# Decoder layer with attention, a recurrence, layer norms and routed experts

A Trainium2 kernel in raw Bass, and a series of changes to it. Each change is traced through the code, then its result is given.

The kernel handles the batch in pairs of sequences. A prologue of 64 steps runs attention, the recurrence and the expert routing for pair 0. A loop then interleaves pair `b + 1`'s steps with the expert slots of pair `b`, and a tail runs the last pair's experts. PE does the matmuls and transposes into eight PSUM tensors (`up_ps`, `down_ps` and `bank`), ACT and DVE evacuate them and do most of the elementwise work, GPSIMD forms low weight parts and root terms, and SP moves data. Each engine has its own instruction stream, and counted semaphores, with thresholds scaled by the pair or expert index, order the handovers of buffers and banks.

## The inputs

The reference program's inputs, by name, type and shape:

~~~text
x: float32 [16, 128, 256]
ctx_1024: float32 [16, 128, 256]
L0_attn_wq: float32 [16, 256, 16]
L0_attn_bq: float32 [16, 1, 16]
L0_attn_wk: float32 [16, 256, 16]
L0_attn_bk: float32 [16, 1, 16]
L0_attn_wv: float32 [16, 256, 16]
L0_attn_bv: float32 [16, 1, 16]
L0_attn_wo: float32 [256, 256]
L0_attn_bo: float32 [256]
L0_xattn_w: float32 [256]
L0_xattn_u: float32 [256]
L0_ffn_Wg: float32 [8, 256]
L0_ffn_W1: float32 [8, 256, 1024]
L0_ffn_b1: float32 [8, 1024]
L0_ffn_W2: float32 [8, 1024, 256]
L0_ffn_b2: float32 [8, 256]
~~~

## The kernel

This version passes the check below. Parts that the changes do not touch are left out, as marked.

~~~python
from contextlib import ExitStack
import concourse.bass as bass
from concourse import mybir
F32 = mybir.dt.float32
F32R = mybir.dt.float32r
F16 = mybir.dt.float16
BF16 = mybir.dt.bfloat16
ALU = mybir.AluOpType
ACT = mybir.ActivationFunctionType
AX_X = mybir.AxisListType.X
P = 128
EPS = 1e-5
def decoder_layer(nc, x, ctx_in, wq, wk, wv, wo, cols, bv, bo, wg, w1, b1, w2, b2, out):
    B, S, D = x.shape
    E, _, F = w1.shape
    H = 16
    DH = D // H
    C = D // P
    HC = H // C
    HQ = HC // 2
    FC = F // P
    G = FC // 2
    PAIR = 2
    NPAIR = B // PAIR
    TOK = PAIR * S
    BOTH = 2 * TOK
    VW = DH + 1
    QUADS = PAIR * C * 2
    UNITS = PAIR * C
    SLOTS = 2 * G
    RING = 4
    PW = C * F // G
    assert S == P and C == 2 and DH == 16 and BOTH == 512 and NPAIR * PAIR == B
    assert SLOTS * E > ROUTE_STEP[-1] and E % 2 == 0
    with ExitStack() as ctx:
        def sb(name, shape, dt=F32):
            return ctx.enter_context(nc.sbuf_tensor(name, shape, dt))
        def sem(name):
            return ctx.enter_context(nc.semaphore(name))
# ... lines 40 to 88 left out
        y1t = sb("y1t", [P, C, PAIR, S])
        ctx_t = sb("ctx_t", [P, C, PAIR, S])
        exp_k = sb("exp_k", [P, C, PAIR, S])
        exp_uk = sb("exp_uk", [P, C, PAIR, S])
        inc_a = sb("inc_a", [P, C, PAIR, S])
        inc_b = sb("inc_b", [P, C, PAIR, S])
        x2 = sb("x2", [P, PAIR, D])
        next_hi = sb("next_hi", [P, C, TOK], F32R)
        next_lo = sb("next_lo", [P, C, TOK], F32R)
        x2t_hi = sb("x2t_hi", [P, C, TOK], F32R)
        x2t_lo = sb("x2t_lo", [P, C, TOK], F32R)
        logits = sb("logits", [P, PAIR, E])
        route_exps = sb("route_exps", [P, PAIR, E])
        route_max = sb("route_max", [P, PAIR])
        route_sum = sb("route_sum", [P, PAIR])
        route_inv = sb("route_inv", [P, PAIR])
        next_gate = sb("next_gate", [P, PAIR, E])
        gate = sb("gate", [P, PAIR, E])
        w1_raw = sb("w1_raw", [P, 2, C * F])
        w2_raw = sb("w2_raw", [P, 2, C * F])
        w1_hi = sb("w1_hi", [P, C * F], F32R)
        w1_lo = sb("w1_lo", [P, C * F], F32R)
        w2_hi = sb("w2_hi", [P, C * F], F32R)
        w2_lo = sb("w2_lo", [P, C * F], F32R)
        h_all = sb("h_all", [P, RING, BOTH])
        h_hi = sb("h_hi", [P, G, BOTH], F32R)
        h_lo = sb("h_lo", [P, G, BOTH], F32R)
        acc = sb("acc", [P, PAIR, D])
        projections = w2_raw[:, 1].rearrange("p (i c d) -> p i c d", i=4, c=C)
        w1h = w1_hi[:].rearrange("p (c f) -> p c f", c=C)
        w1l = w1_lo[:].rearrange("p (c f) -> p c f", c=C)
        w2h = w2_hi[:].rearrange("p (c d) -> p c d", c=FC)
        w2l = w2_lo[:].rearrange("p (c d) -> p c d", c=FC)
        gt_hi = xt_hi[:].rearrange("p c n -> p (c n)")[0:E, 0:TOK]
        gt_lo = xt_lo[:].rearrange("p c n -> p (c n)")[0:E, 0:TOK]
        logits_t = exp_uk[:].rearrange("p c j t -> p (c j t)")[:, 0:TOK]
        scan_a, scan_b = inc_a, inc_b
        mix = exp_k[:]
        up_ps = [ctx.enter_context(nc.psum_tensor(f"up_ps{i}", [P, BOTH], F32)) for i in range(2)]
        down_ps = [ctx.enter_context(nc.psum_tensor(f"down_ps{i}", [P, 512], F32)) for i in range(2)]
        bank = [ctx.enter_context(nc.psum_tensor(f"bank{i}", [P, 512], F32)) for i in range(4)]
        def group(w, g):
            return w.rearrange("p (c f) -> p c f", c=C)[:, :, g * F // G:(g + 1) * F // G]
        def by_chunk(t):
            return t[:].rearrange("p (c n) -> p c n", c=C)
        def by_head(t):
            return t[:].rearrange("p (h t) -> p h t", h=HQ)
        def by_tile(t):
            return t[:].rearrange("p (j d) -> p j d", j=PAIR)
        def by_cjt(t):
            return t[:].rearrange("p (c j t) -> p c j t", c=C, j=PAIR)
# ... lines 140 to 227 left out
        CONSTS = 8
        def first(p):
            return isinstance(p, int) and p == 0
# ... lines 231 to 233 left out
            def load_pair(p):
                sp.wait_ge(xt_ps, p)
                sp.wait_ge(x_bo_ready, p)
                sp.dma_start(x_in[:], x[bass.ds(PAIR * p, PAIR)].rearrange("j s d -> s j d")).then_inc(x_loaded, 16)
                sp.wait_ge(ctx_t_ps, p)
                sp.dma_start(ctx_sb[:], ctx_in[bass.ds(PAIR * p, PAIR)].rearrange("j s d -> s j d")).then_inc(ctx_loaded, 16)
            def load_w1(e, n, parity, reused=True):
                if reused:
                    sp.wait_ge(w1_ready, G * (n - 1))
                w = w1[e] if isinstance(e, int) else w1[bass.ds(e, 1)].rearrange("a r f -> (a r) f")
                sp.dma_start(w1_raw[:, parity].rearrange("p (c f) -> p c f", c=C), w.rearrange("(c p) f -> p c f", p=P))\
                    .then_inc(w1_loaded[parity], 16)
            def load_w2(e, n, parity, reused=True):
                if reused:
                    sp.wait_ge(w2_ready, G * (n - 1))
                w = w2[e] if isinstance(e, int) else w2[bass.ds(e, 1)].rearrange("a r d -> (a r) d")
                sp.dma_start(w2_raw[:, parity].rearrange("p (c d) -> p c d", c=FC), w.rearrange("(c p) d -> p c d", p=P))\
                    .then_inc(w2_loaded[parity], 16)
            def store(b):
                sp.wait_ge(out_ready, b + 1)
                sp.dma_start(out[bass.ds(PAIR * b, PAIR)].rearrange("j s d -> s j d"), acc[:]).then_inc(stored, 16)
                sp.wait_ge(stored, 16 * (b + 1))
                sp.sem_inc(acc_free, 1)
# ... lines 257 to 275 left out
            def load_weights(b):
                for e in range(E):
                    load_w1((e + 2) % E, b * E + (e + 2), e % 2)
                    load_w2((e + 2) % E, b * E + (e + 2), e % 2)
# ... lines 280 to 291 left out
        def _(pe):
            def product(ps, hi, lo, rhs_hi, rhs_lo, first=True, last=True):
                nc.tensor.matmul(ps, hi, rhs_hi, start=first, stop=False)
                nc.tensor.matmul(ps, hi, rhs_lo, start=False, stop=False)
                return nc.tensor.matmul(ps, lo, rhs_hi, start=False, stop=last)
            def project(ps, which, c):
                for kc in range(C):
                    cols = slice(c * P, (c + 1) * P)
                    mm = product(ps, proj_hi[:, which, kc, cols], proj_lo[:, which, kc, cols],
                                 xt_hi[:, kc, :], xt_lo[:, kc, :], kc == 0, kc == C - 1)
                return mm
            def project_rows(ps, which, j):
                for kc in range(C):
                    rows = slice(j * S, (j + 1) * S)
                    mm = product(ps, xt_hi[:, kc, rows], xt_lo[:, kc, rows],
                                 proj_hi[:, which, kc, :], proj_lo[:, which, kc, :], kc == 0, kc == C - 1)
                return mm
            def turn(dst, src):
                for c in range(C):
                    for j in range(PAIR):
                        mm = nc.tensor.transpose(dst[:, c, j * S:(j + 1) * S], src[:, j, c * P:(c + 1) * P], ident[:])
                return mm
# ... lines 314 to 326 left out
            def turn_probs(p, u):
                if u == 0 and not first(p):
                    pe.wait_ge(x2_ready, p)
                for i in range(2):
                    g = 2 * u + i
                    pe.wait_ge(probs_ready, QUADS * p + (g + 1))
                    for h in range(HQ):
                        mm = nc.tensor.transpose(by_head(bank[2 + i])[:, h, :], probs[:, u % 2, i, h, :], ident[:])
                    mm.then_inc(pt_ps, 1)
            def weigh_values(p, u):
                c, j = divmod(u, PAIR)
# ... lines 338 to 341 left out
                for i in range(2):
                    pe.wait_ge(pt_ready, QUADS * p + (2 * u + i + 1))
                    for h in range(HQ):
# ... lines 345 to 352 left out
                        mm = nc.tensor.matmul(ps, lo, v_mid[:, j, head, :], start=False, stop=True)
                    mm.then_inc(pv_ps, 1)
            def attend(p, s):
                if s == X_STEP:
                    pe.wait_ge(x_loaded, 16 * (p + 1))
                    turn(by_chunk(bank[0]), x_in).then_inc(xt_ps, 1)
                if s == QK_STEP:
                    if first(p):
                        pe.wait_ge(proj_ready, 2)
                    else:
                        pe.wait_ge(ctx_t_ready, p)
                    pe.wait_ge(xt_ready, p + 1)
                    project(by_chunk(bank[1])[:, 0, :], 0, 0)
                    project(by_chunk(bank[1])[:, 1, :], 0, 1).then_inc(q_ps, 1)
                    project(by_chunk(bank[2])[:, 0, :], 1, 0)
                    project(by_chunk(bank[2])[:, 1, :], 1, 1).then_inc(k_ps, 1)
                if s == V_STEP:
                    if first(p):
                        pe.wait_ge(proj_ready, 4)
                    else:
                        pe.wait_ge(y1_sum, p)
                    project_rows(by_tile(bank[3])[:, 0, :], 2, 0)
                    project_rows(by_tile(bank[3])[:, 1, :], 2, 1).then_inc(v_ps, 1)
                if s == SCORE_STEP[0]:
                    pe.wait_ge(q_ready, p + 1)
                    if not first(p):
                        pe.wait_ge(exps_ready, p)
                for u in range(UNITS):
                    if s == SCORE_STEP[u]:
                        scores(p, u)
                    if s == TURN_STEP[u]:
                        turn_probs(p, u)
                    if s == VALUE_STEP[u]:
                        weigh_values(p, u)
                if s == ATT_STEP:
                    pe.wait_ge(att_ready, UNITS * (p + 1))
                    turn(by_chunk(bank[2]), att).then_inc(att_t_ps, 1)
                if s == WO_STEP:
                    pe.wait_ge(att_t_ready, p + 1)
                    project_rows(by_tile(bank[3])[:, 0, :], 3, 0)
                    project_rows(by_tile(bank[3])[:, 1, :], 3, 1).then_inc(wo_ps, 1)
                if s == CTX_STEP:
                    pe.wait_ge(ctx_loaded, 16 * (p + 1))
                    turn(by_chunk(bank[1]), ctx_sb).then_inc(ctx_t_ps, 1)
                if s == Y1_STEP:
                    pe.wait_ge(y1_ready, p + 1)
                    turn(by_chunk(bank[0]), y1).then_inc(y1t_ps, 1)
                if s == BACK_STEP:
                    pe.wait_ge(mix_ready, p + 1)
                    for j in range(PAIR):
                        for c in range(C):
                            mm = nc.tensor.transpose(by_tile(bank[2])[:, j, c * P:(c + 1) * P], mix[:, c, j, :], ident[:])
                    mm.then_inc(x2_ps, 1)
            def route(b, part):
                if part == 0:
                    pe.wait_ge(x2_ready, b + 1)
                    for c in range(C):
                        for t in range(PAIR):
                            mm = nc.tensor.transpose(bank[c][:, t * S:(t + 1) * S], x2[:, t, c * P:(c + 1) * P], ident[:])
                        mm.then_inc(x2t_ps, 1)
                if part == 1:
                    if first(b):
                        pe.wait_ge(dve_setup, DVE_SETUP)
                    pe.wait_ge(x2t_ready, C * (b + 1))
                    for kc in range(C):
                        mm = product(bank[2][:, 0:TOK], wg_hi[:, kc, :], wg_lo[:, kc, :],
                                     next_hi[:, kc, :], next_lo[:, kc, :], kc == 0, kc == C - 1)
                    mm.then_inc(logits_t_ps, 1)
                if part == 2:
                    pe.wait_ge(logits_t_ready, b + 1)
                    for t in range(PAIR):
                        mm = nc.tensor.transpose(bank[3][:, t * P:(t + 1) * P], logits_t[:, t * S:(t + 1) * S], ident[:])
                    mm.then_inc(logits_ps, 1)
                if part == 4:
                    pe.wait_ge(gate_ready, b + 1)
                    for t in range(PAIR):
                        mm = nc.tensor.transpose(bank[2][0:E, t * S:(t + 1) * S], next_gate[:, t, :], ident[:])
                    mm.then_inc(gate_t_ps, 1)
                if part == 5:
                    pe.wait_ge(gate_t_ready, b + 1)
                    for t in range(PAIR):
                        rows = slice(t * S, (t + 1) * S)
                        mm = product(by_tile(bank[0])[:, t, :], gt_hi[:, rows], gt_lo[:, rows], b2_hi[:], b2_lo[:])
                    mm.then_inc(b2_ps, 1)
            def up(n, g):
                pe.wait_ge(w1_ready, G * n + (g + 1))
                if g >= 2:
                    pe.wait_ge(gelu_done, G * n + (g - 1))
                for k in range(2):
                    cols = slice((2 * g + k) * P, (2 * g + k + 1) * P)
                    for kc in range(C):
                        mm = product(up_ps[g % 2][:, k * TOK:(k + 1) * TOK], w1h[:, kc, cols], w1l[:, kc, cols],
                                     x2t_hi[:, kc, :], x2t_lo[:, kc, :], kc == 0, kc == C - 1)
                mm.then_inc(up_done, 1)
            def down(n, g):
                pe.wait_ge(w2_ready, G * n + (g + 1))
                pe.wait_ge(h_ready, G * n + (g + 1))
                for k in range(2):
                    c = 2 * g + k
                    for t in range(PAIR):
                        cols = slice(k * TOK + t * S, k * TOK + (t + 1) * S)
                        mm = product(down_ps[t][:, 0:D], h_hi[:, g, cols], h_lo[:, g, cols],
                                     w2h[:, c, :], w2l[:, c, :], c == 0, c == FC - 1)
                        if c == FC - 1:
                            mm.then_inc(down_done, 1)
            def expert(n, g):
                if g < G:
                    up(n, g)
                else:
                    down(n, g - G)
            pe.wait_ge(masks_made, MASKS)
            for s in ALL_STEPS:
                attend(0, s)
                if s in ROUTE_STEP:
                    route(0, ROUTE_STEP.index(s))
            with pe.Fori(0, NPAIR - 1) as b:
                pe.wait_ge(x2t_moved, b * 2 + 2)
                for e in range(E):
                    for g in range(SLOTS):
                        s = e * SLOTS + g
                        expert(b * E + e, g)
                        if s == X_STEP:
                            pe.wait_ge(x2_biased, b + 1)
                        attend(b + 1, s)
                        if s in ROUTE_STEP:
                            route(b + 1, ROUTE_STEP.index(s))
            pe.wait_ge(x2t_moved, 2 * NPAIR)
            with pe.Fori(0, E) as e:
                for g in range(SLOTS):
                    expert(e + (NPAIR - 1) * E, g)
        @block.scalar
        def _(act):
            def attend(p, s):
                if s == X_STEP:
                    act.wait_ge(xt_ps, p + 1)
                    nc.scalar.activation(xt_hi[:], by_chunk(bank[0]), ACT.Copy).then_inc(xt_hi_ready, 1)
                if s == QK_STEP:
                    act.wait_ge(q_ps, p + 1)
                    for dst in (q_all, q_hi):
                        for c in range(C):
                            a = nc.scalar.activation(dst[:, c, :], by_chunk(bank[1])[:, c, :], ACT.Identity,
                                                     bias=bq_scaled[:, c:c + 1], scale=DH ** -0.5)
                    a.then_inc(q_hi_ready, 1)
                    act.wait_ge(k_ps, p + 1)
                    for dst in (k_both[:, 0], k_hi):
                        for c in range(C):
                            a = nc.scalar.activation(dst[:, c, :], by_chunk(bank[2])[:, c, :], ACT.Identity,
                                                     bias=bqk[:, 1, c:c + 1])
                    a.then_inc(k_hi_ready, 1)
                for u in range(UNITS):
                    if s == EXP_STEP[u]:
                        for i in range(2):
                            act.wait_ge(shifted, QUADS * p + (2 * u + i + 1))
                            nc.scalar.activation(probs[:, u % 2, i], probs[:, u % 2, i], ACT.Exp).then_inc(probs_ready, 1)
                    if s == TURN_STEP[u]:
                        for i in range(2):
                            g = 2 * u + i
                            act.wait_ge(pt_ps, QUADS * p + (g + 1))
                            if u > 0:
                                act.wait_ge(pv_ps, QUADS * p + (g - 1))
                            nc.scalar.activation(pt_hi[:, i], by_head(bank[2 + i]), ACT.Copy).then_inc(pt_hi_ready, 1)
                if s == ATT_STEP:
                    act.wait_ge(att_t_ps, p + 1)
                    nc.scalar.activation(xt_hi[:], by_chunk(bank[2]), ACT.Copy).then_inc(att_hi_ready, 1)
                if s == CTX_STEP:
                    act.wait_ge(ctx_t_ps, p + 1)
                    nc.scalar.activation(ctx_t[:], by_cjt(bank[1]), ACT.Copy).then_inc(ctx_t_ready, 1)
                if s == XEXP_STEP:
                    act.wait_ge(y1t_ps, p + 1)
                    k = by_cjt(bank[0])
                    nc.scalar.activation(exp_k[:], k, ACT.Exp)
                    nc.scalar.activation(inc_b[:, :, :, 2:S], k[:, :, :, 1:S - 1], ACT.Exp, scale=-1.0)
                    for c in range(C):
                        nc.scalar.activation(exp_uk[:, c], k[:, c], ACT.Exp, bias=wu[:, 1, c:c + 1])
                    a = nc.scalar.activation(y1t[:], k, ACT.Copy)
                    a.then_inc(exps_ready, 1)
            def route(b, part):
                if part == 0:
                    for c in range(C):
                        act.wait_ge(x2t_ps, C * b + (c + 1))
                        nc.scalar.activation(next_hi[:, c, :], bank[c][:, 0:TOK], ACT.Copy).then_inc(x2t_hi_ready, 1)
                if part == 1:
                    act.wait_ge(logits_t_ps, b + 1)
                    nc.scalar.activation(logits_t, bank[2][:, 0:TOK], ACT.Copy).then_inc(logits_t_ready, 1)
                if part == 3:
                    act.wait_ge(route_step, 4 * b + 2)
                    nc.scalar.activation(route_exps[:], logits[:], ACT.Exp).then_inc(route_exp, 1)
                if part == 4:
                    act.wait_ge(gate_t_ps, b + 1)
                    nc.scalar.activation(gt_hi, bank[2][0:E, 0:TOK], ACT.Copy).then_inc(gate_hi_ready, 1)
            def hidden_hi(n, g):
                act.wait_ge(gelu_done, G * n + (g + 1))
                nc.scalar.activation(h_hi[:, g, :], h_all[:, g, :], ACT.Copy).then_inc(h_hi_ready, 1)
            def hidden(n, e, g):
                act.wait_ge(up_done, G * n + (g + 1))
                for k in range(2):
                    bias = (b1_all[:, e * FC + 2 * g + k:e * FC + 2 * g + k + 1] if isinstance(e, int)
                            else b1_all[:, bass.ds(e * FC + (2 * g + k), 1)])
                    a = nc.scalar.activation(h_all[:, g, k * TOK:(k + 1) * TOK], up_ps[g % 2][:, k * TOK:(k + 1) * TOK],
                                             ACT.Gelu_apprx_tanh, bias=bias)
                a.then_inc(gelu_done, 1)
                if g > 0:
                    hidden_hi(n, g - 1)
                if g == G - 1:
                    hidden_hi(n, g)
            def move():
                nc.scalar.activation(x2t_hi[:], next_hi[:].bitcast(F32), ACT.Copy).then_inc(x2t_moved, 1)
            def split_projection(i):
                nc.scalar.activation(proj_hi[:, i], projections[:, i], ACT.Copy).then_inc(proj_hi_ready, 1)
            act.wait_ge(proj_loaded, 16 * 4)
            split_projection(0)
            split_projection(1)
            attend(0, X_STEP)
            split_projection(2)
            split_projection(3)
            act.wait_ge(consts_loaded, 16 * CONSTS)
            nc.scalar.activation(bq_scaled[:], bqk[:, 0, :], ACT.Copy, scale=DH ** -0.5).then_inc(act_setup, 1)
            nc.scalar.activation(b2_hi[:], b2_raw[:], ACT.Copy).then_inc(act_setup, 1)
            act.wait_ge(dve_setup, 1)
            nc.scalar.activation(wg_hi[:, :, 0:E], wg_raw[:], ACT.Copy).then_inc(act_setup, 1)
            act.wait_ge(act_setup, 3)
            for s in ALL_STEPS[X_STEP + 1:]:
                attend(0, s)
                if s == V_STEP:
                    nc.scalar.activation(decay[:, 0, :], wu[:, 0, :], ACT.Exp, scale=-1.0)
                    nc.scalar.activation(decay[:, 1, :], wu[:, 0, :], ACT.Exp).then_inc(decay_ready, 1)
                if s in ROUTE_STEP:
                    route(0, ROUTE_STEP.index(s))
                if s == MOVE_STEP:
                    move()
            with act.Fori(0, NPAIR - 1) as b:
                for e in range(E):
                    for g in range(SLOTS):
                        s = e * SLOTS + g
                        if g < G:
                            hidden(b * E + e, e, g)
                        attend(b + 1, s)
                        if s in ROUTE_STEP:
                            route(b + 1, ROUTE_STEP.index(s))
                        if s == MOVE_STEP:
                            move()
            nc.scalar.activation(spare[:, 4:5], spare[:, 3:4], ACT.Gelu_apprx_tanh)
            with act.Fori(0, E) as e:
                for g in range(G):
                    hidden(e + (NPAIR - 1) * E, e, g)
        @block.vector
        def _(dve):
            def low(dst, src, hi):
                return nc.vector.tensor_tensor(dst, src, hi.bitcast(F32), ALU.subtract)
            def moments_of(src, which, step, base):
                tiles = len(src)
                for j in range(tiles):
                    i = nc.vector.bn_stats(stats[:, j, :], src[j])
                i.then_inc(step, 1)
                dve.wait_ge(step, 2 * base + 1)
                nc.vector.tensor_copy(spare[:, which:which + 1], stats[:, 0, 1:2])
                for j in range(tiles):
                    i = nc.vector.bn_aggr(moments[:, which, j, :], stats[:, j, :])
                i.then_inc(step, 1)
            def norm(src, dst, which, rstd_done, base):
                dve.wait_ge(rstd_done, base + 1)
                for j in range(len(src)):
                    i = nc.vector.tensor_scalar(dst[j], src[j], moments[:, which, j, 0:1], rstd[:, which, j:j + 1],
                                                ALU.subtract, ALU.mult)
                return i
# ... lines 618 to 627 left out
            def heads(t):
                return t[:].rearrange("p j (h e) -> p j h e", h=H)
            def attend(p, s):
                if s == X_STEP:
                    dve.wait_ge(xt_hi_ready, p + 1)
                    low(xt_lo[:], by_chunk(bank[0]), xt_hi[:]).then_inc(xt_ready, 1)
                if s == QK_STEP + 1:
                    dve.wait_ge(q_hi_ready, p + 1)
# ... lines 636 to 656 left out
                for u in range(UNITS):
                    c, j = divmod(u, PAIR)
                    if s == SCORE_STEP[u]:
# ... lines 660 to 664 left out
                        for i in range(2):
# ... lines 666 to 669 left out
                            nc.vector.tensor_tensor(probs[:, u % 2, i], by_head(bank[i]),
                                                    neg_max[:, g, :].rearrange("p (h a) -> p h a", a=1).to_broadcast([P, HQ, S]),
                                                    ALU.add).then_inc(shifted, 1)
                    if s == TURN_STEP[u]:
                        for i in range(2):
# ... lines 675 to 678 left out
                    if s == VALUE_STEP[u]:
                        dve.wait_ge(pv_ps, QUADS * p + (2 * u + 2))
                        rows = bank[u % 2][:, 0:HC * VW].rearrange("p (h e) -> p h e", h=HC)
                        nc.vector.reciprocal(inv_sum[:, u, :], rows[:, :, DH]).then_inc(inv_ready, 1)
                        dve.wait_ge(inv_ready, UNITS * p + (u + 1))
                        nc.vector.tensor_tensor(att[:, j, c * P:(c + 1) * P].rearrange("p (h e) -> p h e", h=HC), rows[:, :, 0:DH],
                                                inv_sum[:, u, :].rearrange("p (h a) -> p h a", a=1).to_broadcast([P, HC, DH]),
                                                ALU.mult).then_inc(att_ready, 1)
                if s == ATT_STEP:
                    dve.wait_ge(att_hi_ready, p + 1)
                    low(xt_lo[:], by_chunk(bank[2]), xt_hi[:]).then_inc(att_t_ready, 1)
                if s == WO_STEP:
                    dve.wait_ge(wo_ps, p + 1)
                    dve.wait_ge(x_bo_ready, p + 1)
                    nc.vector.tensor_tensor(y1[:], by_tile(bank[3]), x_bo[:], ALU.add).then_inc(y1_sum, 1)
                    dve.wait_ge(y1_sum, p + 1)
                    moments_of([y1[:, j] for j in range(PAIR)], 0, ln1_step, p)
                if s == NORM1_STEP:
                    tiles = [y1[:, j] for j in range(PAIR)]
                    norm(tiles, tiles, 0, ln1_rstd, p).then_inc(y1_ready, 1)
                if s == REC_STEP[0]:
# ... lines 700 to 704 left out
                    for i, (state, inc) in enumerate(((scan_a, inc_a), (scan_b, inc_b))):
# ... lines 706 to 708 left out
                                                                 0.0, ALU.mult, ALU.add)
                        o.then_inc(xa_step, 1)
                if s == REC_STEP[1]:
                    flat = mix.rearrange("p c j t -> p (c j) t")
                    dve.wait_ge(xa_step, 6 * p + 3)
                    nc.vector.tensor_tensor(mix, ctx_t[:], scan_b[:], ALU.mult).then_inc(xa_step, 1)
                    dve.wait_ge(xa_step, 6 * p + 4)
                    nc.vector.tensor_tensor(flat, flat, ramp[:].rearrange("p (a t) -> p a t", a=1).to_broadcast([P, C * PAIR, S]),
                                            ALU.add).then_inc(xa_step, 1)
                if s == REC_STEP[2]:
                    dve.wait_ge(xa_step, 6 * p + 5)
                    nc.vector.tensor_tensor(mix, mix, exp_uk[:], ALU.mult).then_inc(xa_step, 1)
                    dve.wait_ge(xa_step, 6 * p + 6)
                    dve.wait_ge(mix_a_ready, p + 1)
                    nc.vector.tensor_tensor(mix, mix, y1t[:], ALU.add).then_inc(mix_ready, 1)
                if s == BACK_STEP:
                    dve.wait_ge(x2_ps, p + 1)
                    moments_of([by_tile(bank[2])[:, j] for j in range(PAIR)], 1, ln2_step, p)
                if s == NORM2_STEP:
                    norm([by_tile(bank[2])[:, j] for j in range(PAIR)], [x2[:, j] for j in range(PAIR)], 1, ln2_rstd, p).then_inc(x2_ready, 1)
            def over_experts(v):
                return v[:].rearrange("p (t a) -> p t a", a=1).to_broadcast([P, PAIR, E])
            def route(b, part):
                if part == 0:
                    for c in range(C):
                        dve.wait_ge(x2t_hi_ready, C * b + (c + 1))
                        low(next_lo[:, c, :], bank[c][:, 0:TOK], next_hi[:, c, :]).then_inc(x2t_ready, 1)
                if part == 2:
                    dve.wait_ge(logits_ps, b + 1)
                    lg = bank[3][:, 0:PAIR * P].rearrange("p (t e) -> p t e", t=PAIR)[:, :, 0:E]
                    nc.vector.tensor_reduce(route_max[:], lg, AX_X, ALU.max, negate=True).then_inc(route_step, 1)
                    dve.wait_ge(route_step, 4 * b + 1)
                    nc.vector.tensor_tensor(logits[:], lg, over_experts(route_max), ALU.add).then_inc(route_step, 1)
                if part == 3:
                    dve.wait_ge(route_exp, b + 1)
                    nc.vector.tensor_reduce(route_sum[:], route_exps[:], AX_X, ALU.add).then_inc(route_step, 1)
                    dve.wait_ge(route_step, 4 * b + 3)
                    nc.vector.reciprocal(route_inv[:], route_sum[:]).then_inc(route_step, 1)
                    dve.wait_ge(route_step, 4 * b + 4)
                    nc.vector.tensor_tensor(next_gate[:], route_exps[:], over_experts(route_inv), ALU.mult).then_inc(gate_ready, 1)
                if part == 4:
                    dve.wait_ge(gate_hi_ready, b + 1)
                    low(gt_lo, bank[2][0:E, 0:TOK], gt_hi).then_inc(gate_t_ready, 1)
                if part == 5:
                    dve.wait_ge(b2_ps, b + 1)
                    nc.vector.tensor_tensor(x2[:], by_tile(bank[0]), x2[:], ALU.add).then_inc(x2_biased, 1)
            def take_gates(b):
                dve.wait_ge(gate_ready, b + 1)
                nc.vector.tensor_copy(gate[:], next_gate[:]).then_inc(gates_taken, 1)
            def hidden_lo(n, g):
                dve.wait_ge(h_hi_ready, G * n + (g + 1))
                low(h_lo[:, g, :], h_all[:, g, :], h_hi[:, g, :]).then_inc(h_ready, 1)
            def add_expert(n, e, first=False):
                for t in range(PAIR):
                    dve.wait_ge(down_done, PAIR * n + (t + 1))
                    weight = gate[:, t, e:e + 1] if isinstance(e, int) else gate[:, t, bass.ds(e, 1)]
                    nc.vector.scalar_tensor_tensor(out=acc[:, t, :], in0=down_ps[t][:, 0:D], scalar=weight,
                                                   in1=x2[:, t, :] if first else acc[:, t, :],
                                                   op0=ALU.mult, op1=ALU.add).then_inc(added, 1)
            def split_w2(n, parity, half):
                dve.wait_ge(w2_loaded[parity], 16 * (half + 1))
                for g in range(G):
                    cols = slice(g * PW, (g + 1) * PW)
                    nc.vector.tensor_copy(w2_hi[:, cols], w2_raw[:, parity, cols]).then_inc(w2_hi_ready, 1)
            def split_w1(n, parity, half, groups):
                if 0 in groups:
                    dve.wait_ge(w1_loaded[parity], 16 * (half + 1))
                for g in groups:
                    nc.vector.tensor_copy(group(w1_hi[:], g), group(w1_raw[:, parity], g)).then_inc(w1_hi_ready, 1)
            def expert(n, e, g, parity, half, start=False, last=False):
                if 0 < g < G:
                    hidden_lo(n, g - 1)
                if g == G - 1:
                    hidden_lo(n, g)
                if g in W1_GROUPS and not last:
                    split_w1(n + 1, 1 - parity, half + parity, W1_GROUPS[g])
                if g == SLOTS - 1:
                    add_expert(n, e, start)
                    if not last:
                        split_w2(n + 1, 1 - parity, half + parity)
            def move():
                nc.vector.tensor_copy(x2t_lo[:], next_lo[:].bitcast(F32)).then_inc(x2t_moved, 1)
            def finish(b, part):
                tiles = [acc[:, t] for t in range(PAIR)]
                if part == 0:
                    dve.wait_ge(added, PAIR * E * (b + 1))
                    moments_of(tiles, 2, ln3_step, b)
                else:
                    norm(tiles, tiles, 2, ln3_rstd, b).then_inc(out_ready, 1)
            def split_projection(i):
                dve.wait_ge(proj_hi_ready, i + 1)
                low(proj_lo[:, i], projections[:, i], proj_hi[:, i]).then_inc(proj_ready, 1)
# ... lines 801 to 809 left out
            dve.wait_ge(dve_setup, 2)
            nc.vector.tensor_tensor_scan(ramp[:], ones[:], ones[:], 0.0, ALU.mult, ALU.add).then_inc(dve_setup, 1)
            dve.wait_ge(dve_setup, 3)
            nc.vector.tensor_scalar(ramp[:], ramp[:], -2.0, 0.0, ALU.add, ALU.max)
# ... lines 814 to 819 left out
            for s in ALL_STEPS[X_STEP + 1:]:
# ... lines 821 to 825 left out
                if s == V_STEP:
                    dve.wait_ge(act_setup, 3)
                    low(wg_lo[:, :, 0:E], wg_raw[:], wg_hi[:, :, 0:E])
                    low(b2_lo[:], b2_raw[:], b2_hi[:]).then_inc(dve_setup, 1)
                if s == ATT_STEP:
                    dve.wait_ge(decay_ready, 1)
                    for i in range(2):
                        for c in range(C):
                            a = nc.vector.tensor_scalar(decay_row[:, i, c, :], ones[:], decay[:, i, c:c + 1], None, ALU.mult)
                    a.then_inc(dve_setup, 1)
                    dve.wait_ge(dve_setup, DVE_SETUP)
                if s in ROUTE_STEP:
                    route(0, ROUTE_STEP.index(s))
                if s == MOVE_STEP:
                    move()
            take_gates(0)
            with dve.Fori(0, NPAIR - 1) as b:
                dve.wait_ge(x2_biased, b + 1)
                dve.wait_ge(gates_taken, b + 1)
                for e in range(E):
                    for g in range(SLOTS):
                        s = e * SLOTS + g
                        attend(b + 1, s)
                        if s == SLOTS - 1:
                            dve.wait_ge(acc_free, b + 1)
                        expert(b * E + e, e, g, e % 2, b * (E // 2) + e // 2, start=e == 0)
                        if s == E * SLOTS - 1:
                            finish(b, 0)
                        if s in ROUTE_STEP:
                            route(b + 1, ROUTE_STEP.index(s))
                        if s == MOVE_STEP:
                            move()
                finish(b, 1)
                take_gates(b + 1)
            first_n = (NPAIR - 1) * E
            dve.wait_ge(x2_biased, NPAIR)
            dve.wait_ge(gates_taken, NPAIR)
            dve.wait_ge(acc_free, NPAIR)
            for g in range(SLOTS):
                expert(first_n, 0, g, 0, first_n // 2, start=True)
            with dve.Fori(0, E // 2 - 1) as k:
                for j in range(1, 3):
                    for g in range(SLOTS):
                        expert(k * 2 + (first_n + j), k * 2 + j, g, j % 2, k + (first_n + j) // 2)
            for g in range(SLOTS):
                expert(NPAIR * E - 1, E - 1, g, 1, NPAIR * E // 2 - 1, last=True)
            finish(NPAIR - 1, 0)
            finish(NPAIR - 1, 1)
        @block.gpsimd
        def _(pool):
            def root(which, tiles, step, eps_done, rstd_done, base):
                pool.wait_ge(step, 2 * base + 2)
                nc.gpsimd.tensor_tensor(var_eps[:, which, 0:tiles], moments[:, which, 0:tiles, 1], eps_row[:, 0:tiles],
                                        ALU.add).then_inc(eps_done, 1)
                pool.wait_ge(eps_done, base + 1)
                nc.gpsimd.tensor_tensor(rstd[:, which, 0:tiles], var_eps[:, which, 0:tiles], power[:, 0:tiles],
                                        ALU.pow).then_inc(rstd_done, 1)
            def attend(p, s):
                if s == X_STEP:
                    pool.wait_ge(x_loaded, 16 * (p + 1))
                    if not first(p):
                        pool.wait_ge(y1_sum, p)
                    for j in range(PAIR):
                        i = nc.gpsimd.tensor_tensor(x_bo[:, j], x_in[:, j], bo_all[:], ALU.add)
                    i.then_inc(x_bo_ready, 1)
                if s == WO_STEP:
                    root(0, PAIR, ln1_step, ln1_eps, ln1_rstd, p)
                if s == MIX_A_STEP:
                    pool.wait_ge(xa_step, 6 * p + 2)
                    pool.wait_ge(exps_ready, p + 1)
                    nc.gpsimd.tensor_tensor(y1t[:], y1t[:], scan_a[:], ALU.add).then_inc(mix_a_ready, 1)
                if s == BACK_STEP:
                    root(1, PAIR, ln2_step, ln2_eps, ln2_rstd, p)
            def split_w2(n, g, parity):
                pool.wait_ge(w2_hi_ready, G * n + (g + 1))
                cols = slice(g * PW, (g + 1) * PW)
                nc.gpsimd.tensor_tensor(w2_lo[:, cols], w2_raw[:, parity, cols], w2_hi[:, cols].bitcast(F32),
                                        ALU.subtract).then_inc(w2_ready, 1)
            def split_w1(n, g, parity):
                pool.wait_ge(w1_hi_ready, G * n + (g + 1))
                nc.gpsimd.tensor_tensor(group(w1_lo[:], g), group(w1_raw[:, parity], g), group(w1_hi[:], g).bitcast(F32),
                                        ALU.subtract).then_inc(w1_ready, 1)
            def expert(n, g, parity, last=False):
                if g < G - 1:
                    split_w2(n, g + 1, parity)
                elif g < SLOTS - 1 and not last:
                    split_w1(n + 1, g - (G - 1), 1 - parity)
                elif g == SLOTS - 1 and not last:
                    split_w2(n + 1, 0, 1 - parity)
            def finish(b):
                root(2, PAIR, ln3_step, ln3_eps, ln3_rstd, b)
# ... lines 917 to 945 left out
            with pool.Fori(0, E // 2 - 1) as k:
                for j in range(1, 3):
                    for g in range(SLOTS):
                        expert(k * 2 + (first_n + j), g, j % 2)
            for g in range(SLOTS):
                expert(NPAIR * E - 1, g, 1, last=True)
            finish(NPAIR - 1)
X_STEP, QK_STEP, V_STEP, VSPLIT_STEP = 1, 3, 5, 13
SCORE_STEP = [8, 10, 24, 26]
EXP_STEP = [12, 13, 28, 29]
TURN_STEP = [14, 17, 30, 32]
VALUE_STEP = [16, 19, 31, 34]
ATT_STEP, CTX_STEP, WO_STEP, NORM1_STEP, Y1_STEP = 36, 37, 38, 40, 42
XEXP_STEP, MIX_A_STEP, BACK_STEP, NORM2_STEP = 44, 46, 53, 55
DIAGONAL_STEP = [[4, 5, 5, 6], [19, 20, 21, 22]]
REC_STEP = [45, 48, 49]
ROUTE_STEP = [57, 58, 59, 60, 62, 63]
W1_GROUPS = {2: [0], 3: [1], 4: [2, 3]}
MOVE_STEP = 61
ALL_STEPS = range(64)
MASKS = 6
DVE_SETUP = 5
def kernel(**inputs):
    import numpy as _np
    import concourse.bacc as _bacc
    from concourse.bass_utils import run_bass_kernel_spmd as _run
    a = {k.replace("L0_", ""): _np.asarray(v) for k, v in inputs.items()}
    D = a["x"].shape[2]
    E, F = a["ffn_b1"].shape
# ... lines 975 to 987 left out
    for name, v in laid.items():
        arrays[f"in_{name}_dram"] = _np.ascontiguousarray(v)
        args.append(nc.dram_tensor(f"in_{name}_dram", v.shape, mybir.dt.from_np(v.dtype), kind="ExternalInput").ap())
    out = nc.dram_tensor("out_dram", a["x"].shape, F32, kind="ExternalOutput").ap()
# ... lines 992 to 994 left out
~~~

## The check

Each version is built for the chip and then run in the instruction-level simulator with its race detector on. The run must end, and the outputs must be finite and agree with the reference within bounds. A version can fail by a data race (a PSUM bank conflict among them), a semaphore race, a deadlock, NaN or inf, wrong values, a read of memory that it has not written, or a refusal by the build. The simulator fills memory that was never written with NaN and refuses most reads of bytes that still belong to an earlier tile.

## Change 1, to the kernel above

~~~diff
--- before.py
+++ after.py
@@ -98,6 +98,8 @@
         x2t_hi = sb("x2t_hi", [P, C, TOK], F32R)
         x2t_lo = sb("x2t_lo", [P, C, TOK], F32R)
         logits = sb("logits", [P, PAIR, E])
+        gate_t_hi = sb("gate_t_hi", [E, TOK], F32R)
+        gate_t_lo = sb("gate_t_lo", [E, TOK], F32R)
         route_exps = sb("route_exps", [P, PAIR, E])
         route_max = sb("route_max", [P, PAIR])
         route_sum = sb("route_sum", [P, PAIR])
@@ -370,7 +372,7 @@
                     if first(p):
                         pe.wait_ge(proj_ready, 4)
                     else:
-                        pe.wait_ge(y1_sum, p)
+                        pe.wait_ge(x2_biased, p)
                     project_rows(by_tile(bank[3])[:, 0, :], 2, 0)
                     project_rows(by_tile(bank[3])[:, 1, :], 2, 1).then_inc(v_ps, 1)
                 if s == SCORE_STEP[0]:
@@ -432,7 +434,7 @@
                     pe.wait_ge(gate_t_ready, b + 1)
                     for t in range(PAIR):
                         rows = slice(t * S, (t + 1) * S)
-                        mm = product(by_tile(bank[0])[:, t, :], gt_hi[:, rows], gt_lo[:, rows], b2_hi[:], b2_lo[:])
+                        mm = product(by_tile(bank[3])[:, t, :], gt_hi[:, rows], gt_lo[:, rows], b2_hi[:], b2_lo[:])
                     mm.then_inc(b2_ps, 1)
             def up(n, g):
                 pe.wait_ge(w1_ready, G * n + (g + 1))
@@ -471,13 +473,17 @@
                     for g in range(SLOTS):
                         s = e * SLOTS + g
                         expert(b * E + e, g)
-                        if s == X_STEP:
-                            pe.wait_ge(x2_biased, b + 1)
+                        if s in GATE_STEP:
+                            route(b, 4 + GATE_STEP.index(s))
                         attend(b + 1, s)
                         if s in ROUTE_STEP:
                             route(b + 1, ROUTE_STEP.index(s))
             pe.wait_ge(x2t_moved, 2 * NPAIR)
-            with pe.Fori(0, E) as e:
+            for g in range(SLOTS):
+                expert((NPAIR - 1) * E, g)
+                if g in GATE_STEP:
+                    route(NPAIR - 1, 4 + GATE_STEP.index(g))
+            with pe.Fori(1, E) as e:
                 for g in range(SLOTS):
                     expert(e + (NPAIR - 1) * E, g)
         @block.scalar
@@ -586,13 +592,19 @@
                         s = e * SLOTS + g
                         if g < G:
                             hidden(b * E + e, e, g)
+                        if s in GATE_STEP:
+                            route(b, 4 + GATE_STEP.index(s))
                         attend(b + 1, s)
                         if s in ROUTE_STEP:
                             route(b + 1, ROUTE_STEP.index(s))
                         if s == MOVE_STEP:
                             move()
             nc.scalar.activation(spare[:, 4:5], spare[:, 3:4], ACT.Gelu_apprx_tanh)
-            with act.Fori(0, E) as e:
+            for g in range(G):
+                hidden((NPAIR - 1) * E, 0, g)
+                if g in GATE_STEP:
+                    route(NPAIR - 1, 4 + GATE_STEP.index(g))
+            with act.Fori(1, E) as e:
                 for g in range(G):
                     hidden(e + (NPAIR - 1) * E, e, g)
         @block.vector
@@ -751,7 +763,7 @@
                     low(gt_lo, bank[2][0:E, 0:TOK], gt_hi).then_inc(gate_t_ready, 1)
                 if part == 5:
                     dve.wait_ge(b2_ps, b + 1)
-                    nc.vector.tensor_tensor(x2[:], by_tile(bank[0]), x2[:], ALU.add).then_inc(x2_biased, 1)
+                    nc.vector.tensor_tensor(x2[:], by_tile(bank[3]), x2[:], ALU.add).then_inc(x2_biased, 1)
             def take_gates(b):
                 dve.wait_ge(gate_ready, b + 1)
                 nc.vector.tensor_copy(gate[:], next_gate[:]).then_inc(gates_taken, 1)
@@ -840,13 +852,15 @@
                     move()
             take_gates(0)
             with dve.Fori(0, NPAIR - 1) as b:
-                dve.wait_ge(x2_biased, b + 1)
-                dve.wait_ge(gates_taken, b + 1)
                 for e in range(E):
                     for g in range(SLOTS):
                         s = e * SLOTS + g
+                        if s in GATE_STEP:
+                            route(b, 4 + GATE_STEP.index(s))
                         attend(b + 1, s)
                         if s == SLOTS - 1:
+                            dve.wait_ge(x2_biased, b + 1)
+                            dve.wait_ge(gates_taken, b + 1)
                             dve.wait_ge(acc_free, b + 1)
                         expert(b * E + e, e, g, e % 2, b * (E // 2) + e // 2, start=e == 0)
                         if s == E * SLOTS - 1:
@@ -858,10 +872,13 @@
                 finish(b, 1)
                 take_gates(b + 1)
             first_n = (NPAIR - 1) * E
-            dve.wait_ge(x2_biased, NPAIR)
-            dve.wait_ge(gates_taken, NPAIR)
-            dve.wait_ge(acc_free, NPAIR)
             for g in range(SLOTS):
+                if g in GATE_STEP:
+                    route(NPAIR - 1, 4 + GATE_STEP.index(g))
+                if g == SLOTS - 1:
+                    dve.wait_ge(x2_biased, NPAIR)
+                    dve.wait_ge(gates_taken, NPAIR)
+                    dve.wait_ge(acc_free, NPAIR)
                 expert(first_n, 0, g, 0, first_n // 2, start=True)
             with dve.Fori(0, E // 2 - 1) as k:
                 for j in range(1, 3):
@@ -956,10 +973,11 @@
 TURN_STEP = [14, 17, 30, 32]
 VALUE_STEP = [16, 19, 31, 34]
 ATT_STEP, CTX_STEP, WO_STEP, NORM1_STEP, Y1_STEP = 36, 37, 38, 40, 42
-XEXP_STEP, MIX_A_STEP, BACK_STEP, NORM2_STEP = 44, 46, 53, 55
+XEXP_STEP, MIX_A_STEP, BACK_STEP, NORM2_STEP = 44, 48, 53, 55
 DIAGONAL_STEP = [[4, 5, 5, 6], [19, 20, 21, 22]]
-REC_STEP = [45, 48, 49]
-ROUTE_STEP = [57, 58, 59, 60, 62, 63]
+REC_STEP = [48, 49, 50]
+ROUTE_STEP = [57, 59, 60, 61]
+GATE_STEP = [0, 1]
 W1_GROUPS = {2: [0], 3: [1], 4: [2, 3]}
 MOVE_STEP = 61
 ALL_STEPS = range(64)
~~~

The change moves gate transpose and bias product (`route` parts 4 and 5) into the next pair's first steps, puts the product in `bank[3]`, and shifts the recurrence steps. Two things are to be checked: whether `gt_hi` and `gt_lo`, as views of `xt_hi` and `xt_lo`, are fully read before the next pair overwrites them, and whether `bank[3]` is free at each new write.

At step 0 ACT writes `gt_hi`, and DVE's `low(gt_lo, bank[2][0:E, 0:TOK], gt_hi)` reads it and raises `gate_t_ready`. At step 1 PE waits for that count, issues the part 5 products, and only then runs `turn(by_chunk(bank[0]), x_in).then_inc(xt_ps, 1)`. ACT overwrites `xt_hi` after `act.wait_ge(xt_ps, p + 1)`. The Trainium skill's page "TensorE: Matmul & The Clock Gate" states that matmuls complete in program order, so this count covers PE's reads and, through PE's wait, DVE's. DVE overwrites `xt_lo` behind its own `dve.wait_ge(b2_ps, b + 1)`. Both views are fully read.

`bank[3]` holds the logits from step 60. DVE's second read of them raises `route_step` to `4 * b + 2`. ACT waits for that and raises `route_exp`; DVE then raises `gate_ready`, for which PE waits in part 4, so part 5 finds the bank free. DVE's bias add raises `x2_biased` to `b + 1`. At step 5 `pe.wait_ge(x2_biased, p)`, with p = b + 1, holds the V projection until that read has ended.

Verdict: it passes the check.

Result: the version passed the check.

## Change 2, on top of change 1

~~~diff
--- before.py
+++ after.py
@@ -117,12 +117,11 @@
         h_lo = sb("h_lo", [P, G, BOTH], F32R)
         acc = sb("acc", [P, PAIR, D])
         projections = w2_raw[:, 1].rearrange("p (i c d) -> p i c d", i=4, c=C)
+        gt_hi, gt_lo = gate_t_hi[:], gate_t_lo[:]
         w1h = w1_hi[:].rearrange("p (c f) -> p c f", c=C)
         w1l = w1_lo[:].rearrange("p (c f) -> p c f", c=C)
         w2h = w2_hi[:].rearrange("p (c d) -> p c d", c=FC)
         w2l = w2_lo[:].rearrange("p (c d) -> p c d", c=FC)
-        gt_hi = xt_hi[:].rearrange("p c n -> p (c n)")[0:E, 0:TOK]
-        gt_lo = xt_lo[:].rearrange("p c n -> p (c n)")[0:E, 0:TOK]
         logits_t = exp_uk[:].rearrange("p c j t -> p (c j t)")[:, 0:TOK]
         scan_a, scan_b = inc_a, inc_b
         mix = exp_k[:]
@@ -730,6 +729,7 @@
                 if s == REC_STEP[2]:
                     dve.wait_ge(xa_step, 6 * p + 5)
                     nc.vector.tensor_tensor(mix, mix, exp_uk[:], ALU.mult).then_inc(xa_step, 1)
+                if s == REC_STEP[3]:
                     dve.wait_ge(xa_step, 6 * p + 6)
                     dve.wait_ge(mix_a_ready, p + 1)
                     nc.vector.tensor_tensor(mix, mix, y1t[:], ALU.add).then_inc(mix_ready, 1)
@@ -973,11 +973,11 @@
 TURN_STEP = [14, 17, 30, 32]
 VALUE_STEP = [16, 19, 31, 34]
 ATT_STEP, CTX_STEP, WO_STEP, NORM1_STEP, Y1_STEP = 36, 37, 38, 40, 42
-XEXP_STEP, MIX_A_STEP, BACK_STEP, NORM2_STEP = 44, 48, 53, 55
+XEXP_STEP, MIX_A_STEP, BACK_STEP, NORM2_STEP = 44, 51, 53, 55
 DIAGONAL_STEP = [[4, 5, 5, 6], [19, 20, 21, 22]]
-REC_STEP = [48, 49, 50]
+REC_STEP = [48, 49, 50, 52]
 ROUTE_STEP = [57, 59, 60, 61]
-GATE_STEP = [0, 1]
+GATE_STEP = [0, 2]
 W1_GROUPS = {2: [0], 3: [1], 4: [2, 3]}
 MOVE_STEP = 61
 ALL_STEPS = range(64)
~~~

The change binds `gt_hi` and `gt_lo` to `gate_t_hi` and `gate_t_lo`, moves `route` part 5 to step 2, and splits the last recurrence step in two. Two things are to be checked: whether DVE's `x2_biased` read of `bank[3]` ends before the V projection writes that bank, and whether `mix_a_ready` and `mix_ready` are each reached before their waiters block progress.

Part 5 for pair `b` runs at step 2. PE's products raise `b2_ps` to `b + 1`; DVE waits for that, and its add over `by_tile(bank[3])` raises `x2_biased` to `b + 1` on completion. At step 5 PE runs `attend(b + 1, s)`, so in `pe.wait_ge(x2_biased, p)` p is b + 1, exactly that add. The wait stands before `project_rows`, and the products it depends on were issued three steps earlier. The read has ended. The writes of `xt_hi` and `xt_lo` at `X_STEP`, step 1, now come before part 5, but they do not touch its operands, which are separate buffers.

GPSIMD raises `mix_a_ready` at step 51, after `xa_step` at `6 * p + 2` and `exps_ready` at `p + 1`. ACT supplies the latter at step 44. DVE has passed `6 * p + 3` by step 49. `W1_GROUPS` names four groups, so `G` is 4 and step 51 is slot 3; GPSIMD's split there needs group 0 of `w1_hi_ready`, which DVE copies at slot 2. DVE waits for `mix_a_ready` only at step 52, behind all of this. Its last add then raises `mix_ready`, which PE awaits at step 53, after the `up` calls of slots 0 to 3. Both counts are reached.

Verdict: it passes the check.

Result: the version passed the check.

## Change 3, on top of change 1

~~~diff
--- before.py
+++ after.py
@@ -117,12 +117,11 @@
         h_lo = sb("h_lo", [P, G, BOTH], F32R)
         acc = sb("acc", [P, PAIR, D])
         projections = w2_raw[:, 1].rearrange("p (i c d) -> p i c d", i=4, c=C)
+        gt_hi, gt_lo = gate_t_hi[:], gate_t_lo[:]
         w1h = w1_hi[:].rearrange("p (c f) -> p c f", c=C)
         w1l = w1_lo[:].rearrange("p (c f) -> p c f", c=C)
         w2h = w2_hi[:].rearrange("p (c d) -> p c d", c=FC)
         w2l = w2_lo[:].rearrange("p (c d) -> p c d", c=FC)
-        gt_hi = xt_hi[:].rearrange("p c n -> p (c n)")[0:E, 0:TOK]
-        gt_lo = xt_lo[:].rearrange("p c n -> p (c n)")[0:E, 0:TOK]
         logits_t = exp_uk[:].rearrange("p c j t -> p (c j t)")[:, 0:TOK]
         scan_a, scan_b = inc_a, inc_b
         mix = exp_k[:]
~~~

The change binds `gt_hi` and `gt_lo` to the separate buffers `gate_t_hi` and `gate_t_lo` in place of views of `xt_hi` and `xt_lo`. Two things are to be checked: whether every element of the new buffers that `route` part 5 reads is written first, and whether the product's reads for one pair end before `route` part 4 rewrites the buffers for the next.

`gate_t_hi` and `gate_t_lo` have shape `[E, TOK]`, with `TOK` equal to two spans of `S`. In part 4 PE transposes both tiles into `bank[2][0:E, t * S:(t + 1) * S]` and raises `gate_t_ps`. ACT waits for it and copies `bank[2][0:E, 0:TOK]` over all of `gt_hi`. DVE waits for `gate_hi_ready` and writes all of `gt_lo`, raising `gate_t_ready`. PE waits for that at `b + 1` before part 5 reads `gt_hi[:, rows]` and `gt_lo[:, rows]` for the two row ranges. Every element read has been written for this pair.

The next rewrite of `gt_hi` is ACT's, behind `gate_t_ps` at `b + 2`. PE raises that with transposes issued one loop trip, or the tail, after pair `b`'s products, and its matmuls complete in program order, so the products have finished reading. DVE's earlier read of `gt_hi` ended before PE passed `gate_t_ready`. DVE rewrites `gt_lo` after `gate_hi_ready` at `b + 2`, behind that ACT copy, and has itself already waited for `b2_ps` at `b + 1`. Neither buffer is rewritten early.

Verdict: it passes the check.

Result: the version passed the check.

## Change 4, on top of change 3

~~~diff
--- before.py
+++ after.py
@@ -371,7 +371,7 @@
                     if first(p):
                         pe.wait_ge(proj_ready, 4)
                     else:
-                        pe.wait_ge(x2_biased, p)
+                        pe.wait_ge(y1_sum, p)
                     project_rows(by_tile(bank[3])[:, 0, :], 2, 0)
                     project_rows(by_tile(bank[3])[:, 1, :], 2, 1).then_inc(v_ps, 1)
                 if s == SCORE_STEP[0]:
~~~

The change makes PE wait at `V_STEP`, for pairs after the first, on `y1_sum` in place of `x2_biased`. Two things are to be checked: whether DVE's read of the bias product in `bank[3]` is ordered before `project_rows` writes that bank, through `xt_ready` or another wait, and whether the previous pair's `logits` read of `bank[3]` is ordered before it as well.

At step 1 DVE first runs `route(b, 5)`, whose add reads `by_tile(bank[3])`, and then `attend(b + 1, s)`, whose `low(xt_lo[:], by_chunk(bank[0]), xt_hi[:])` raises `xt_ready`. The Trainium skill's page "VectorE: DVE Perf Modes" shows the next op issuing after the previous op's last input is consumed, and the queue is strict FIFO. A completed `low` therefore means that the bias read is over. PE executes `pe.wait_ge(xt_ready, p + 1)` at step 3, with p = b + 1, and reaches `project_rows` on `bank[3]` at step 5. `y1_sum` at `p` is reached with the addition at the previous pair's step 38, but `xt_ready` supplies the order.

The logits are read twice in part 2. The first read raises `route_step` to `4 * b + 1`, the second to `4 * b + 2`. ACT waits for the second and raises `route_exp`; DVE waits for that, and its chain ends in `gate_ready`. PE passes `pe.wait_ge(gate_ready, b + 1)` at step 0, in part 4. Both reads precede the projection.

Verdict: it passes the check.

Result: the version passed the check.

## Change 5, on top of change 2

~~~diff
--- before.py
+++ after.py
@@ -472,8 +472,8 @@
                     for g in range(SLOTS):
                         s = e * SLOTS + g
                         expert(b * E + e, g)
-                        if s in GATE_STEP:
-                            route(b, 4 + GATE_STEP.index(s))
+                        if s == X_STEP:
+                            pe.wait_ge(x2_biased, b + 1)
                         attend(b + 1, s)
                         if s in ROUTE_STEP:
                             route(b + 1, ROUTE_STEP.index(s))
~~~

The change replaces PE's in-loop calls of `route` parts 4 and 5 with a wait on `x2_biased` at `X_STEP`. Two things are to be checked: whether `gate_t_ps` and `b2_ps` still receive each increment that ACT and DVE wait for in the loop, and whether `x2_biased` can reach `b + 1` without work that PE issues after that wait.

ACT and DVE still call `route(b, 4 + GATE_STEP.index(s))` inside the loop. The only increment of `gate_t_ps` is PE's `mm.then_inc(gate_t_ps, 1)` in part 4, and the only one of `b2_ps` is in part 5. `ROUTE_STEP` has four entries, so the prologue issues parts 0 to 3 alone. PE now reaches parts 4 and 5 once, as `route(NPAIR - 1, 4 + GATE_STEP.index(g))` behind the loop: one increment each against `NPAIR` waits.

In the first trip ACT stops at step 0 at `act.wait_ge(gate_t_ps, b + 1)`, with 0 of 1. DVE stops at step 0 at `dve.wait_ge(gate_hi_ready, b + 1)`, with 0 of 1, because ACT's copy behind its own wait raises that count. DVE raises `x2_biased` only in part 5, at step 2. PE stops at step 1 at `pe.wait_ge(x2_biased, b + 1)`, with 0 of 1. PE waits for DVE, DVE for ACT, and ACT for a transpose that PE issues only after the loop. `V_STEP` asks for the same `x2_biased` count at step 5, but `X_STEP` is met first. No engine can advance.

Verdict: it deadlocks.

Result: the version deadlocked.

~~~text
DeadlockException: Deadlock detected!
simulate(): machine quiescent with 8 timeline(s) still parked — deadlock:
  Core 0: ACT waits for PE, PE waits for DVE, DVE waits for ACT.
  The program has branches, so an instruction said to be still to come may never run.
  Core 0: ACT is stuck at I-2310 (Activation, kernel.py:547): gate_t_ps (Sem165) is 0 and must be >= 1. PE I-1975 (Matmult, kernel.py:430) would add 1, but comes 1154 instructions after I-4193, where PE is stuck.
  Core 0: PE is stuck at I-4193 (FusedRegOps, just before kernel.py:313): x2_biased (Sem171) is 0 and must be >= 1. DVE I-3000 (TensorTensor, kernel.py:766) would add 1, but comes 5 instructions after I-2986, where DVE is stuck; 1 more instruction would add to it.
[cut]
~~~

## Change 6, to the kernel above

~~~diff
--- before.py
+++ after.py
@@ -370,7 +370,7 @@
                     if first(p):
                         pe.wait_ge(proj_ready, 4)
                     else:
-                        pe.wait_ge(y1_sum, p)
+                        pe.wait_ge(x2_biased, p)
                     project_rows(by_tile(bank[3])[:, 0, :], 2, 0)
                     project_rows(by_tile(bank[3])[:, 1, :], 2, 1).then_inc(v_ps, 1)
                 if s == SCORE_STEP[0]:
~~~

The change makes PE wait at `V_STEP`, for pairs after the first, on `x2_biased` in place of `y1_sum`. Two things are to be checked: whether `x2_biased` at `p` implies that DVE has finished every earlier read of `bank[3]`, the `y1_sum` addition included, and whether `x2_biased` reaches `p` without anything PE issues after this wait.

DVE's add at `WO_STEP` reads `by_tile(bank[3])`, raises `y1_sum`, and is followed by `dve.wait_ge(y1_sum, p + 1)`, so everything DVE does later comes after that read. The logits are read in part 2 by two operations that raise `route_step` to `4 * b + 1` and `4 * b + 2`. ACT waits for the second and raises `route_exp`; DVE waits for that and raises `gate_ready`. PE's gate transpose, ACT's `gate_hi_ready`, DVE's `gate_t_ready` and PE's `b2_ps` follow by waits, and the add behind `b2_ps` raises `x2_biased`. At count `p`, pair p - 1's addition and both of its logits reads have therefore ended.

Part 5 for pair p - 1 belongs to step 63, in the prologue or in the preceding trip, so PE issued its product before this trip began. In this trip p is b + 1, and PE has already executed `pe.wait_ge(x2_biased, b + 1)` at step 1. Semaphore increments only raise the count, so at step 5 the same threshold is already met and the wait needs nothing that PE issues after it.

Verdict: it passes the check.

Result: the version passed the check.

## Change 7, on top of change 1

~~~diff
--- before.py
+++ after.py
@@ -117,6 +117,7 @@
         h_lo = sb("h_lo", [P, G, BOTH], F32R)
         acc = sb("acc", [P, PAIR, D])
         projections = w2_raw[:, 1].rearrange("p (i c d) -> p i c d", i=4, c=C)
+        gt_hi, gt_lo = gate_t_hi[:], gate_t_lo[:]
         w1h = w1_hi[:].rearrange("p (c f) -> p c f", c=C)
         w1l = w1_lo[:].rearrange("p (c f) -> p c f", c=C)
         w2h = w2_hi[:].rearrange("p (c d) -> p c d", c=FC)
@@ -372,7 +373,7 @@
                     if first(p):
                         pe.wait_ge(proj_ready, 4)
                     else:
-                        pe.wait_ge(x2_biased, p)
+                        pe.wait_ge(y1_sum, p)
                     project_rows(by_tile(bank[3])[:, 0, :], 2, 0)
                     project_rows(by_tile(bank[3])[:, 1, :], 2, 1).then_inc(v_ps, 1)
                 if s == SCORE_STEP[0]:
~~~

The change adds a binding of `gt_hi` and `gt_lo` to `gate_t_hi` and `gate_t_lo` above the existing one, and makes `V_STEP` wait on `y1_sum` in place of `x2_biased`. Two things are to be checked: whether the buffers that `gt_hi` and `gt_lo` finally name are not overwritten before `route` part 5 reads them, and whether DVE's bias read of `bank[3]` precedes the V projection.

The added line names `gate_t_hi` and `gate_t_lo`, but the lines below it, beginning `gt_hi = xt_hi[:]` and `gt_lo = xt_lo[:]`, bind both names again before any engine's code uses them. `route` therefore works on the `xt_hi` and `xt_lo` views. ACT next overwrites `xt_hi` after `xt_ps` at `p + 1`, which PE raises at step 1 behind part 5's products; matmuls complete in program order, and PE had waited for `gate_t_ready`, which covers DVE's read. DVE overwrites `xt_lo` after its own wait for `b2_ps`. Part 5 reads intact buffers.

At step 1 DVE issues the bias add over `by_tile(bank[3])`, then the `low` that raises `xt_ready`. The Trainium skill's page "PSUM — Partial Sum Buffer" calls the VectorE queue strict FIFO, and the `low` stands behind the add in it, so it takes its inputs after the add's. PE waits for `xt_ready` at `p + 1` at step 3 and writes `bank[3]` at step 5. So the bias read precedes the projection, although `y1_sum` at `p` was reached back at the previous pair's step 38.

Verdict: it passes the check.

Result: the version passed the check.
